# A change to a kernel

A Trainium2 kernel in raw Bass. Each change is traced through the code before it is run; then its result is given, and at the end why.

## The inputs

From the reference program:

~~~python
kernel_name = 'mk_adaln_d2_jaxref_r8_25f4c0'
~~~

The reference program's inputs, by name, type and shape:

~~~text
L0_attn_x: float32 [4, 512, 256]
L0_attn_wq: float32 [256, 256]
L0_attn_bq: float32 [256]
L0_attn_wk: float32 [256, 256]
L0_attn_bk: float32 [256]
L0_attn_wv: float32 [256, 256]
L0_attn_bv: float32 [256]
L0_attn_wo: float32 [256, 256]
L0_attn_bo: float32 [256]
L0_ffn_gate_w: float32 [256, 8]
L0_ffn_w_gate: float32 [8, 256, 176]
L0_ffn_w_up: float32 [8, 256, 176]
L0_ffn_w_down: float32 [8, 176, 256]
L0_ffn_sw_gate: float32 [256, 352]
L0_ffn_sw_up: float32 [256, 352]
L0_ffn_sw_down: float32 [352, 256]
L0_c: float32 [4, 256]
L0_wmod: float32 [256, 1536]
L1_attn_w_q: float32 [256, 2048]
L1_attn_w_kv: float32 [256, 1024]
L1_attn_w_dense: float32 [2048, 256]
L1_ffn_gate_w: float32 [32, 256]
L1_ffn_w1: float32 [32, 128, 256]
L1_ffn_w2: float32 [32, 256, 128]
L1_ffn_w3: float32 [32, 128, 256]
L1_ffn_sw1: float32 [256, 256]
L1_ffn_sw2: float32 [256, 256]
L1_ffn_sw3: float32 [256, 256]
L1_c: float32 [4, 256]
L1_wmod: float32 [256, 1536]
~~~

## The kernel

This version passes the check below. Parts that the changes do not touch are left out, as marked.

~~~python
from contextlib import ExitStack
import numpy as np
import concourse.bass as bass
from concourse import mybir
ALU = mybir.AluOpType
ACT = mybir.ActivationFunctionType
AX = mybir.AxisListType
F32 = mybir.dt.float32
F32R = mybir.dt.float32r
I32 = mybir.dt.int32
U32 = mybir.dt.uint32
P = 128
B, S, D = 4, 512, 256
KT = D // P
# ... lines 15 to 20 left out
HALF0 = H0 // 4
# ... lines 22 to 27 left out
ROW = D + 2
# ... lines 29 to 34 left out
        self.sem, self.n = sem, 0
    def up(self, by=1):
        self.n += by
        return self.sem, self.n
class Banks:
    def __init__(self, first, n):
        self.first, self.n, self.turn = first, n, 0
        self.free = {first + i: None for i in range(n)}
        self.had = {}
    def next(self):
        for _ in range(self.n):
            bank = self.first + self.turn % self.n
# ... lines 47 to 51 left out
class Kernel:
    def __init__(self, nc, ins, out, stack):
        self.nc, self.ins, self.out, self.stack = nc, ins, out, stack
        self.pe, self.dve, self.act, self.pool, self.sp = nc.tensor, nc.vector, nc.scalar, nc.gpsimd, nc.sync
# ... lines 56 to 64 left out
        self.lnw = self.sb(stack, "ln_work", [P, 5, NT])
        self.eps = self.sb(stack, "eps", [P, 1])
        self.c = self.sb(stack, "c", [P, 2, KT, B])
        self.silu_c = self.sb(stack, "silu_c", [P, 2, KT, B])
        self.gate_work = self.sb(stack, "gate_work", [P, 2, 3, 2, KT, B])
# ... lines 70 to 76 stand in the diff
            n = slot_tiles(n_exp, picked)
            self.fills += [(l, a, min(10, n - a)) for a in range(0, n, 10)]
            self.slots.append(nc.dram_tensor(f"slots{l}", (slot_tiles(n_exp, picked) * P, ROW), F32).ap())
            self.results.append(nc.dram_tensor(f"results{l}", (NT * P * picked, D), F32).ap())
    def sb(self, stack, name, shape, dtype=F32, side="left"):
        return stack.enter_context(self.nc.sbuf_tensor(name, shape, dtype, side=side))
    def sem(self, name):
        if name not in self.counts:
            self.counts[name] = Count(self.stack.enter_context(self.nc.semaphore(name)))
        return self.counts[name]
# ... lines 87 to 91 left out
    def barrier(self, but=""):
# ... lines 93 to 99 left out
def begin(k):
    sp, act, pool, ins = k.sp, k.act, k.pool, k.ins
    x_in = ins["x"].rearrange("b (t p) d -> p (b t) d", p=P)
    first, ident = k.sem("dma_x0"), k.sem("dma_ident")
    act.dma_start(k.x[:, 0:TT, :], x_in[:, 0:TT, :]).then_inc(first.sem, 16)
    x0 = first.up(16)
# ... lines 106 to 117 left out
def load_rest_of_x(k):
    sp, rest = k.sp, k.sem("dma_x")
    x_in = k.ins["x"].rearrange("b (t p) d -> p (b t) d", p=P)
    for b in range(1, B):
        tiles = slice(b * TT, (b + 1) * TT)
# ... lines 123 to 126 left out
def fill_slots(k, j, after):
    sp = k.sp
    l, lo, n = k.fills[j]
    fill = k.sem(f"dma_fill{l}")
    if lo == 0:
        sp.wait_ge(*k.empty_ready)
    sp.wait_ge(*after)
    sp.dma_start(k.slots[l][lo * P:(lo + n) * P, :].rearrange("(n p) c -> p n c", p=P),
                 k.empty[:, :].unsqueeze(1).broadcast_to([P, n, ROW])).then_inc(fill.sem, 16)
    k.slots_ready[l] = fill.up(16)
def load_modulation(k, l, part, cols, w):
    sp, ins, loaded = k.sp, k.ins, k.sem(f"dma_mod{l}{part}")
# ... lines 139 to 141 left out
    for i in range(KT):
        sp.dma_start(w[i], ins[f"wmod{l}"][i * P:(i + 1) * P, cols]).then_inc(loaded.sem, 16)
# ... lines 144 to 169 left out
    for which, j in enumerate((1, 4)):
# ... lines 171 to 189 left out
class Norm:
    def __init__(self, k, stack, tag, l, which, n_split, n_32, n_xn=2, h32=None):
        self.k, self.l, self.which, self.n_split, self.n_32 = k, l, which, n_split, n_32
        self.xn = k.sb(stack, f"xn_{tag}", [P, n_xn, D])
        if h32 is None:
            whole = k.sb(stack, f"h32_{tag}", [P, n_32, KT, S])
            h32 = [whole[:, i] for i in range(n_32)]
        self.h32 = h32
        if n_split:
            self.hh = k.sb(stack, f"h_hi_{tag}", [P, n_split, KT, S], F32R)
            self.hl = k.sb(stack, f"h_lo_{tag}", [P, n_split, KT, S], F32R)
# ... lines 201 to 204 left out
        self.turned, self.h_ready, self.split_ready = {}, {}, {}
        self.banks = {}
        self.split_free = [None] * max(n_split, 1)
        self.n_xn, self.xn_of = 0, {}
    def vector_stats(self, tiles, lo=0):
# ... lines 210 to 212 left out
        for i, tile in enumerate(tiles):
            if i == 0 or k.x_ready[tile] != k.x_ready[tiles[i - 1]]:
                dve.wait_ge(*k.x_ready[tile])
            dve.bn_stats(k.stats[:, lo + i, :], k.x[:, tile, :]).then_inc(s.sem, 1)
            s.up()
        dve.wait_ge(s.sem, s.n)
        for i in range(len(tiles)):
            dve.bn_aggr(k.mv[:, lo + i, :], k.stats[:, lo + i, :]).then_inc(s.sem, 1)
            s.up()
        self.at = slice(lo, lo + len(tiles))
# ... lines 223 to 259 left out
    def vector_xn(self, b, t, at):
# ... lines 261 to 264 left out
        dve.tensor_scalar(self.xn[:, n, :], k.x[:, b * TT + t, :], k.mv[:, at, 0:1], k.lnw[:, 4, at:at + 1],
                          ALU.subtract, ALU.mult).then_inc(self.s_xn.sem, 1)
        self.xn_of[b, t] = n, self.s_xn.up()
    def tensor_turn(self, b, t, banks):
# ... lines 269 to 274 left out
        n, ready = self.xn_of[b, t]
        pe.wait_ge(*ready)
# ... lines 277 to 281 left out
    def vector_h(self, b, banks, free=None):
# ... lines 283 to 287 left out
        for i in range(KT):
            dve.tensor_scalar(self.h32[b % self.n_32][:, i, :], k.psum[:, self.banks[b][i], :],
                              mod[:, 2 * (j + 1) + i, b:b + 1], mod[:, 2 * j + i, b:b + 1],
                              ALU.mult, ALU.add).then_inc(s.sem, 1)
            banks.free[self.banks[b][i]] = self.h_ready[b, i] = s.up()
    def scalar_h(self, b, banks):
# ... lines 294 to 296 left out
        for i in range(KT):
            act.activation(self.h32[b % self.n_32][:, i, :], k.psum[:, self.banks[b][i], :], ACT.Identity,
                           bias=mod[:, 2 * j + i, b:b + 1],
                           scale=mod[:, 2 * (j + 1) + i, b:b + 1]).then_inc(s.sem, 1)
            banks.free[self.banks[b][i]] = self.h_ready[b, i] = s.up()
    def scalar_hi(self, b):
        k, act, slot = self.k, self.k.act, b % self.n_split
        if self.split_free[slot]:
            act.wait_ge(*self.split_free[slot])
        for i in range(KT):
            act.wait_ge(*self.h_ready[b, i])
            act.activation(self.hh[:, slot, i, :], self.h32[b % self.n_32][:, i, :],
                           ACT.Copy).then_inc(self.s_hi.sem, 1)
            self.h_ready[b, i, "hi"] = self.s_hi.up()
    def gpsimd_lo(self, b):
        k, pool, slot = self.k, self.k.pool, b % self.n_split
        for i in range(KT):
            pool.wait_ge(*self.h_ready[b, i, "hi"])
            pool.tensor_tensor(self.hl[:, slot, i, :], self.h32[b % self.n_32][:, i, :], self.hh[:, slot, i, :],
                               ALU.subtract).then_inc(self.s_lo.sem, 1)
            self.split_ready[b] = self.s_lo.up()
    def tensor_half(self, b, half, n):
        k, pe = self.k, self.k.pe
        for t in range(2):
            at, ready = self.xn_of[b, 2 * half + t]
            pe.wait_ge(*ready)
# ... lines 323 to 327 left out
    def scalar_half(self, b, half, n):
# ... lines 329 to 331 left out
        for i in range(KT):
            act.activation(self.h32[b % self.n_32][:, i, 2 * half * P:(2 * half + 2) * P],
                           k.psum[:, n, 2 * i * P:(2 * i + 2) * P], ACT.Identity, bias=mod[:, 2 * j + i, b:b + 1],
                           scale=mod[:, 2 * (j + 1) + i, b:b + 1]).then_inc(s.sem, 1)
            self.h_ready[b, half] = s.up()
        return self.h_ready[b, half]
    def scalar_half_hi(self, b, half):
        act, slot, cols = self.k.act, b % self.n_split, slice(2 * half * P, (2 * half + 2) * P)
        if half == 0 and self.split_free[slot]:
            act.wait_ge(*self.split_free[slot])
        act.wait_ge(*self.h_ready[b, half])
        act.activation(self.hh[:, slot, :, cols], self.h32[b % self.n_32][:, :, cols], ACT.Copy).then_inc(self.s_hi.sem, 1)
        self.h_ready[b, half, "hi"] = self.s_hi.up()
    def gpsimd_half_lo(self, b, half):
        pool, slot, cols = self.k.pool, b % self.n_split, slice(2 * half * P, (2 * half + 2) * P)
        pool.wait_ge(*self.h_ready[b, half, "hi"])
# ... lines 348 to 353 stand in the diff
    pe, done = k.pe, k.sem("pe_yT")
    pe.wait_ge(*ready)
    for t in range(TT // 2):
        tile = half * (TT // 2) + t
        for i in range(KT):
# ... lines 359 to 362 left out
def vector_residual(k, b, half, bank, ready):
    dve, done = k.dve, k.sem("dve_x")
    lo = b * TT + half * (TT // 2)
    xs = k.x[:, lo:lo + TT // 2, :].rearrange("p t d -> p (t d)")
    dve.wait_ge(*ready)
    dve.tensor_tensor(xs, xs, k.psum[:, bank, :], ALU.add).then_inc(done.sem, 1)
    t = done.up()
    for i in range(TT // 2):
        k.x_ready[lo + i] = t
    return t
def attention0(k):
    ins, psum = k.ins, k.psum
    pe, dve, act, pool, sp = k.pe, k.dve, k.act, k.pool, k.sp
    with ExitStack() as st:
        sb = lambda name, shape, dt=F32: k.sb(st, "a0_" + name, shape, dt)
        NH, NET, NW = 3, 3, 3 * D
# ... lines 379 to 381 left out
        stk = sb("stk", [P, 2, NH, HALF0, S], F32R)
# ... lines 383 to 389 left out
        norm = Norm(k, st, "a0", 0, 0, 1, 1)
        w_hi, w_lo = sb("w_hi", [P, KT * NW], F32R), sb("w_lo", [P, KT * NW], F32R)
        rope, bias = sb("rope", [P, 3, S]), sb("bias", [P, 4])
        qk = sb("qk", [P, 2, 4, S], F32R)
# ... lines 394 to 399 left out
        s_whi, s_wlo, s_ident = k.sem("act_w_hi"), k.sem("pool_w_lo"), k.sem("act_ident")
        s_qk, s_v, s_vc, s_ropeE, s_ropeO = k.sem("pe_qk"), k.sem("pe_v"), k.sem("act_v"), k.sem("dve_rope"), k.sem("act_rope")
        s_turned, s_qkhi, s_qklo = k.sem("pool_rope"), k.sem("act_qk_hi"), k.sem("pool_qk_lo")
        s_to = [[k.sem(f"dma_qk{i}{x}") for x in range(2)] for i in range(2)]
        s_stk = [k.sem(f"dma_stk{i}") for i in range(NH)]
# ... lines 405 to 414 left out
        outs, cols = (range(4), range(4, 12)), (slice(0, 2 * D), slice(2 * D, 6 * D))
        staged = [(ins["w0_qkv"], w_hi, w_lo, c) for c in range(KT * NW // S)]
        staged += [(ins["w0_o"], wo_hi, wo_lo, c) for c in range(GROUP0 * D // S)]
        n_w = KT * NW // S
        stage_in = {}
# ... lines 420 to 426 left out
        def sync_stage(j):
            src, hi, lo, c = staged[j]
            one = k.sem(f"dma_stage{j}")
            sp.dma_start(stage(j), src[:, c * S:(c + 1) * S]).then_inc(one.sem, 16)
            stage_in[j] = one.up(16)
        def scalar_stage(j):
            src, hi, lo, c = staged[j]
            act.wait_ge(*stage_in[j])
            act.activation(hi[:, c * S:(c + 1) * S], stage(j), ACT.Copy).then_inc(s_whi.sem, 1)
            stage_in[j, "hi"] = s_whi.up()
        def gpsimd_stage(j):
            src, hi, lo, c = staged[j]
            pool.wait_ge(*stage_in[j, "hi"])
            pool.tensor_tensor(lo[:, c * S:(c + 1) * S], stage(j), hi[:, c * S:(c + 1) * S],
                               ALU.subtract).then_inc(s_wlo.sem, 1)
            stage_in[j, "lo"] = s_wlo.up()
        g = Banks(0, 8)
        load_modulation(k, 0, 0, cols[0], wmod[0])
        for j in range(n_w):
# ... lines 446 to 455 left out
        for row in (48, 112):
            pool.dma_start(stk[row:row + 2, 1].rearrange("p a b c -> p (a b c)"),
                           ins["ones"].bitcast(F32R)).then_inc(s_ones.sem, 16)
            ones_in = s_ones.up(16)
        for j in range(n_w, len(staged)):
            sync_stage(j)
        load_modulation(k, 0, 1, cols[1], wmod[1])
# ... lines 463 to 469 left out
        norm.scalar_sd()
        norm.vector_rstd()
        act.wait_ge(*k.ident_ready)
        act.activation(ident_r[:, :], k.ident[:, :], ACT.Copy).then_inc(s_ident.sem, 1)
        ident_r_ready = s_ident.up()
        for j in range(n_w):
            scalar_stage(j)
            gpsimd_stage(j)
        w_ready = stage_in[n_w - 1, "lo"]
        pool.wait_ge(*small)
        pool.tensor_scalar(bias[:, 1:2], bias[:, 1:2], HD0 ** -0.5, None, ALU.mult).then_inc(s_const.sem, 1)
        bias_ready = s_const.up()
        def tensor_bias():
            bank = g.next()
            pe.wait_ge(*small)
            for j in (n_w, n_w + 1):
                pe.wait_ge(*stage_in[j])
            if g.free[bank]:
                pe.wait_ge(*g.free[bank])
            for m in range(KT):
                for gr in range(GROUP0):
                    c = (gr % 2) * D + m * P
                    mm = pe.matmul(psum[:, bank, m:m + 1], stage(n_w + gr // 2)[:, c:c + P], bvp[:, gr:gr + 1],
# ... lines 493 to 495 left out
        def vector_bias(bank, ready):
            dve.wait_ge(*ready)
            dve.tensor_tensor(bo[:, :], bo[:, :], psum[:, bank, 0:KT], ALU.add).then_inc(s_ot.sem, 1)
            g.free[bank] = s_ot.up()
        qk_bank, qk_done, v_done, v_bank, v_ready, pv_done = {}, {}, {}, {}, {}, {}
        work_free, qk_free, oT_free = [None], [[], []], [None]
        o_ready, e_ready, hi_ready, lo_ready, written = {}, {}, {}, {}, {}
        def tensor_qk(b, i, odd):
            qk_bank[b, i, odd] = n = g.next()
            if g.free[n]:
                pe.wait_ge(*g.free[n])
            pe.wait_ge(*norm.split_ready[b])
            if (b, i, odd) == (0, 0, 0):
                pe.wait_ge(*w_ready)
            col = (2 * i + odd) * P
            for kt in range(KT):
                mm = k.mm3(psum[:, n, :], w(kt, col, col + P), norm.split(b, kt), kt == 0, kt == KT - 1)
            mm.then_inc(s_qk.sem, 1)
            qk_done[b, i, odd] = s_qk.up()
        def scalar_rope(b, i):
            n = qk_bank[b, i, 1]
# ... lines 517 to 540 left out
        def scalar_halves(b, i):
# ... lines 542 to 544 left out
            act.activation(qk[:, i, 1, :], turned(b, i)[:, 1, :], ACT.Copy).then_inc(s_qkhi.sem, 1)
            hi_ready[b, i, 1] = s_qkhi.up()
            act.wait_ge(*e_ready[b, i])
            act.activation(qk[:, i, 0, :], turned(b, i)[:, 2, :], ACT.Copy).then_inc(s_qkhi.sem, 1)
            hi_ready[b, i, 0] = s_qkhi.up()
        def gpsimd_halves(b, i):
            for odd in (1, 0):
                pool.wait_ge(*hi_ready[b, i, odd])
                pool.tensor_tensor(qk[:, i, 2 + odd, :], turned(b, i)[:, 2 - odd, :], qk[:, i, odd, :],
                                   ALU.subtract).then_inc(s_qklo.sem, 1)
                lo_ready[b, i] = s_qklo.up()
            if b:
                work_free[0] = lo_ready[b, i]
# ... lines 558 to 569 stand in the diff
            if g.free[n]:
                pe.wait_ge(*g.free[n])
            pe.wait_ge(*norm.split_ready[b])
            for j in range(2):
                t = 2 * pair + j
                for kt in range(KT):
                    mm = k.mm3(psum[:, n, j * D:(j + 1) * D], norm.split(b, kt, slice(t * P, (t + 1) * P)),
# ... lines 577 to 588 left out
                           psum[:, n, :].rearrange("p (t h c) -> p t h c", t=2, c=HD0), ACT.Copy).then_inc(s_vc.sem, 1)
            g.free[n] = v_ready[b] = s_vc.up()
        stk_in, stk_free = {}, {}
        def gpsimd_stack(half, i):
            b, slot = half // 2, half % NH
# ... lines 594 to 603 stand in the diff
        def tensor_scores(G, r):
            p, qt = divmod(r, TT)
            u = 8 * G + r
            n = 2 * (u % 2)
            if u >= 2:
# ... lines 609 to 612 left out
            if r == 0:
                pe.wait_ge(*stk_in[G // 2])
            pair = of(G, p)
            for hh in range(2):
                rows = slice(64 * hh, 64 * hh + 48)
                mm = pe.matmul(psum[:, n + hh, :], pair[rows, 0, qt * P:(qt + 1) * P], pair[rows, 1, :], start=True,
# ... lines 619 to 631 left out
        def gpsimd_ncol(G):
            pairs = ncol[:, G % 2, :, 0:2 * GROUP0].rearrange("p t (h x) -> p t h x", x=2)
            hi, lo = pairs[:, :, :, 0], pairs[:, :, :, 1]
# ... lines 635 to 639 left out
            pool.tensor_copy(hi, nmax[:, G % 2]).then_inc(s_ncol.sem, 1)
            pool.wait_ge(*s_ncol.up())
            pool.tensor_tensor(lo, nmax[:, G % 2], hi, ALU.subtract).then_inc(s_ncol.sem, 1)
# ... lines 643 to 661 left out
        def gpsimd_nmax(G):
            pool.wait_ge(*nrow_ready[G])
            for p in range(2):
                pair = of(G, p)
                for hh in range(2):
                    row = 2 * (2 * p + hh)
                    pool.dma_start(pair[64 * hh + 48:64 * hh + 50, 0, :],
                                   nrow[row:row + 2, G % 2, :]).then_inc(s_nmax[G % 2].sem, 16)
                    nmax_in[G] = s_nmax[G % 2].up(16)
        sT_done, e_done = {}, {}
        def tensor_turned(G, r, hh):
            kt, p = divmod(r, 2)
            u = 2 * (8 * G + r) + hh
            if u >= 2:
                pe.wait_ge(*e_done[u - 2])
            else:
                pe.wait_ge(*g_first.free[4 + hh])
# ... lines 679 to 682 left out
            pair, rows = of(G, p), slice(64 * hh, 64 * hh + 50)
            pe.matmul(psum[:, 4 + hh, :], pair[rows, 1, kt * P:(kt + 1) * P], pair[rows, 0, :], start=True,
# ... lines 685 to 688 left out
        def scalar_exp(G, r, hh):
            kt, p = divmod(r, 2)
            u, n = 2 * (8 * G + r) + hh, TT * G + kt
            if u == 0:
                act.wait_ge(*stage_in[len(staged) - 1, "lo"])
                act.wait_ge(*lo_ready[0, 1])
            if n >= NET and p == 0 and hh == 0:
                act.wait_ge(*pv_done[n - NET])
            act.wait_ge(*sT_done[u])
            act.activation(et[:, n % NET, 2 * p + hh, :], psum[:, 4 + hh, :], ACT.Exp).then_inc(s_e.sem, 1)
# ... lines 699 to 747 left out
        def gpsimd_ctx(G):
            gr = G % GROUP0
            pool.wait_ge(*ctxhi_done[G])
            pool.tensor_tensor(ctx[:, 1, gr, :], ctx32, ctx[:, 0, gr, :], ALU.subtract).then_inc(s_ctxlo.sem, 1)
            ctx_ready[G] = s_ctxlo.up()
        o_bank, o_done, ot_done, y_bank, y_done = {}, {}, {}, {}, {}
        def tensor_out(b, m):
# ... lines 755 to 757 left out
            if (b, m) == (0, 0):
                pe.wait_ge(*stage_in[len(staged) - 1, "lo"])
            pe.wait_ge(*ctx_ready[GROUP0 * b + GROUP0 - 1])
            for gr in range(GROUP0):
                c = slice(gr * D + m * P, gr * D + (m + 1) * P)
# ... lines 763 to 784 left out
        first = g.next()
        modulated = tensor_modulation(k, 0, 0, outs[0], wmod[0], first, None)
        pe.wait_ge(*k.ident_ready)
        for n in range(TT):
            norm.vector_xn(0, n, n)
            norm.tensor_turn(0, n, g)
            if n == 1:
# ... lines 792 to 798 stand in the diff
        for half in range(2):
            tensor_v(0, half)
        for i in range(2):
            scalar_rope(0, i)
            vector_rope(0, i)
# ... lines 804 to 806 left out
        for j in range(n_w, len(staged)):
            scalar_stage(j)
            gpsimd_stage(j)
        for half in range(2):
            scalar_v(0, half)
        for half in range(2):
# ... lines 813 to 815 left out
        first = g.next()
        modulated = tensor_modulation(k, 0, 1, outs[1], wmod[1], first, g.free[first])
# ... lines 818 to 821 left out
        g.free[first] = vector_modulation(k, 0, outs[1], first, modulated)
        h_bank, h_turned, h_done, hi_done, half_ready = {}, {}, {}, {}, {}
        def tensor_rows(b, half):
# ... lines 825 to 827 left out
            for t in range(2):
                at, ready = norm.xn_of[b, 2 * half + t]
                pe.wait_ge(*ready)
# ... lines 831 to 835 left out
        def scalar_rows(b, half):
            n, s, cols = h_bank[b, half], k.sem("act_h"), slice(half * 2 * P, (half + 1) * 2 * P)
            if half == 0:
                act.wait_ge(*lo_of_split[b - 1])
                act.wait_ge(*norm.split_free[0])
            act.wait_ge(*h_turned[b, half])
            for i in range(KT):
                act.activation(norm.h32[0][:, i, cols], psum[:, n, i * 2 * P:(i + 1) * 2 * P], ACT.Identity,
                               bias=k.mod[0][:, i, b:b + 1], scale=k.mod[0][:, 2 + i, b:b + 1]).then_inc(s.sem, 1)
                late.free[n] = h_done[b, half] = s.up()
        def scalar_rows_hi(b, half):
            cols = slice(half * 2 * P, (half + 1) * 2 * P)
# ... lines 848 to 853 stand in the diff
            pool.tensor_tensor(norm.hl[:, 0, :, cols], norm.h32[0][:, :, cols], norm.hh[:, 0, :, cols],
                               ALU.subtract).then_inc(norm.s_lo.sem, 1)
            lo_of_split[b] = norm.split_ready[b] = norm.s_lo.up()
        lo_of_split = {0: norm.split_ready[0]}
        NG = B * H0 // GROUP0
        PER_BATCH = 8 * H0 // GROUP0
        NCOL_AT, NT_AT, EXP_AT, PV_AT, CTX_AT = 8, 9, 13, 16, 23
        OUT_AT, BACK_AT, LAST_AT = (53, 55), (61, 69), ((52, 54), (56, 58))
        late = Banks(7, 1)
# ... lines 863 to 871 stand in the diff
            for G in range(NG):
                r, rest = divmod(s - 8 * G - at, every)
                if 0 <= r < n and rest == 0:
                    yield G, r
        def tensor(s):
# ... lines 877 to 886 left out
            for b, half in ahead(s, ROWS_AT):
                tensor_rows(b, half)
            for b, j in ahead(s, QK_AT):
                tensor_qk(b, j // 2, 1 - j % 2)
            for b, half in ahead(s, V_AT):
                tensor_v(b, half)
            for b in range(B):
                d = s - PER_BATCH * b
                out_at, back_at = LAST_AT if b == B - 1 else (OUT_AT, BACK_AT)
                if d in out_at:
                    tensor_out(b, out_at.index(d))
                if d in back_at:
                    tensor_back(b, back_at.index(d))
        def vector(s):
            for G, r in groups(s, 0, 8):
# ... lines 902 to 907 stand in the diff
                vector_sums(G)
            for G, r in groups(s, CTX_AT + 2):
                vector_ctx(G)
            for b in range(B):
                d = s - PER_BATCH * b - 1
# ... lines 913 to 917 left out
        def scalar(s):
# ... lines 919 to 925 left out
            for b, half in ahead(s, ROWS_AT):
                scalar_rows(b, half)
            for b, half in ahead(s, tuple(d + 1 for d in ROWS_AT)):
                scalar_rows_hi(b, half)
            for b, i in ahead(s, (QK_AT[0] + 1, QK_AT[2] + 1)):
                scalar_rope(b, i)
            for b, i in ahead(s, (QK_AT[1] + 2, QK_AT[3] + 2)):
                scalar_halves(b, i)
            for b, half in ahead(s, tuple(d + 1 for d in V_AT)):
# ... lines 935 to 941 stand in the diff
                gpsimd_ncol(G)
            for G, r in groups(s, NT_AT + 1):
                gpsimd_nmax(G)
            for G, r in groups(s, CTX_AT):
                gpsimd_normalise(G)
            for G, r in groups(s, CTX_AT + 4):
# ... lines 948 to 954 stand in the diff
                sync_to(b, i)
# ... lines 956 to 962 stand in the diff
            gpsimd(s)
            sync(s)
class Front:
    def __init__(self, k, stack, l, n_exp, picked):
        self.k, self.l, self.E, self.picked = k, l, n_exp, picked
        E = n_exp
# ... lines 969 to 983 left out
        self.turned, self.h_ready, self.lg, self.lg_done, self.max_done = ({} for _ in range(5))
        self.exp_done, self.mask_ready, self.count, self.count_done, self.counted = ({} for _ in range(5))
        self.slots_ready, self.weights_done, self.nat_done, self.row_ready, self.end_ready, self.sent = ({} for _ in range(6))
    N_WORK = staticmethod(lambda E: 6 * TT * E + TT * 8 + P + KT * E)
    def work(self, room, rows):
        E, N = self.E, TT * self.E
# ... lines 990 to 995 left out
        self.before = room[:, a + TT * 8:a + TT * 8 + P]
        self.gate_w = room[:, a + TT * 8 + P:a + TT * 8 + P + KT * E].rearrange("p (k e) -> p k e", e=E)
        self.rows, self.rows_free = rows, [None] * len(rows)
        self.s_send = [self.k.sem(f"dma_send{i}") for i in range(len(rows))]
    def sync_load(self):
        k, sp = self.k, self.k.sp
        sp.dma_start(self.gate_w, k.ins[f"router{self.l}"]).then_inc(self.s_load.sem, 16)
        self.s_load.up(16)
        sp.dma_start(self.before, k.ins["before"]).then_inc(self.s_load.sem, 16)
# ... lines 1005 to 1016 left out
    def tensor_rows(self, b, t, norm, outs):
        pe = self.k.pe
        n, ready = norm.xn_of[b, t]
        pe.wait_ge(*ready)
# ... lines 1021 to 1023 left out
        norm.xn_free[n] = self.turned[b, t] = norm.s_xT.up()
    def scalar_rows(self, b, t, cols, srcs, h):
        act, mod, s = self.k.act, self.k.mod[self.l], self.s_h
        act.wait_ge(*self.turned[b, t])
        for i in range(KT):
            act.activation(h[:, i, cols], srcs[i], ACT.Identity, bias=mod[:, 6 + i, b:b + 1],
                           scale=mod[:, 8 + i, b:b + 1]).then_inc(s.sem, 1)
            self.h_ready[b] = s.up()
        return self.h_ready[b]
    def tensor_router(self, b, out, h):
# ... lines 1034 to 1036 left out
        pe.wait_ge(*self.h_ready[b])
# ... lines 1038 to 1137 left out
    def vector_tiles_of(self, b):
# ... lines 1139 to 1149 left out
        else:
            then(v, v.tensor_tensor(delta, new, old, ALU.subtract))
    def tile_ends(self, v, b):
        then, E, prefix = self.then, self.E, self.prefix
        end, first = self.ends[:, b, :], self.per[:, 1, :]
# ... lines 1155 to 1164 left out
        then(v, v.tensor_tensor(first, end, prefix[:, 0, E:2 * E], ALU.subtract))
    def vector_earlier(self, b):
        dve, then, wide, tmp = self.k.dve, self.then, self.wide, self.two[:, :, 0, :]
        first, shift, last_end, old = (self.per[:, i, :] for i in (1, 2, 3, 6 - b % 2))
        self.begin(dve)
        if b:
            then(dve, dve.tensor_tensor(shift, first, old, ALU.subtract))
            then(dve, dve.tensor_tensor(tmp, self.key, wide(old), ALU.is_lt))
            then(dve, dve.tensor_tensor(first, last_end, first, ALU.subtract))
            then(dve, dve.tensor_tensor(tmp, tmp, wide(first), ALU.mult))
    def vector_shift(self, b):
        dve, then, wide, key, tmp = self.k.dve, self.then, self.wide, self.key, self.two[:, :, 0, :]
        first, shift = self.per[:, 1, :], self.per[:, 2, :]
        self.begin(dve)
        then(dve, dve.tensor_tensor(key, key, wide(shift if b else first), ALU.add))
# ... lines 1180 to 1216 left out
    def tensor_natural(self, b, t, outs, h):
        pe = self.k.pe
        pe.wait_ge(*self.h_ready[b])
# ... lines 1220 to 1223 left out
    def scalar_natural(self, b, t, pieces):
        act, r = self.k.act, (b * TT + t) % len(self.rows)
# ... lines 1226 to 1228 left out
        for src, at, n in pieces:
            act.activation(self.rows[r][:, :, at:at + n], src.unsqueeze(1).broadcast_to([P, self.picked, n]),
# ... lines 1231 to 1233 left out
    def gpsimd_copies(self, b, t, row, ready):
        pool, r = self.k.pool, (b * TT + t) % len(self.rows)
        if self.rows_free[r]:
            pool.wait_ge(*self.rows_free[r])
        pool.wait_ge(*ready)
        pool.tensor_copy(self.rows[r][:, :, 0:D], row.unsqueeze(1).broadcast_to([P, self.picked, D])
                         ).then_inc(self.s_copies.sem, 1)
        self.copied[b, t] = self.row_ready[b, t] = self.s_copies.up()
    def gpsimd_place(self, b, t):
        pool, s, r = self.k.pool, self.s_copies, (b * TT + t) % len(self.rows)
        pool.wait_ge(*self.weights_done[b])
        pool.tensor_copy(self.rows[r][:, :, D].bitcast(I32), self.result_of[:, b * TT + t, :]).then_inc(s.sem, 1)
        s.up()
        pool.tensor_copy(self.rows[r][:, :, D + 1], self.weight[:, t, :]).then_inc(s.sem, 1)
        self.end_ready[b, t] = s.up()
    def vector_place(self, b, t):
        dve, s, r = self.k.dve, self.s_ends, (b * TT + t) % len(self.rows)
        if self.rows_free[r]:
            dve.wait_ge(*self.rows_free[r])
        dve.tensor_copy(self.rows[r][:, :, D].bitcast(I32), self.result_of[:, b * TT + t, :]).then_inc(s.sem, 1)
        s.up()
        dve.tensor_copy(self.rows[r][:, :, D + 1], self.weight[:, t, :]).then_inc(s.sem, 1)
        self.end_ready[b, t] = s.up()
    def gpsimd_rows(self, b, t):
        k, pool, T = self.k, self.k.pool, b * TT + t
        r = T % len(self.rows)
# ... lines 1260 to 1265 left out
        for j in range(self.picked):
            pool.indirect_dma_start(k.slots[self.l][:, :],
                                    bass.IndirectOffsetOnAxis(ap=self.slot_of[:, T, j:j + 1], axis=0),
                                    self.rows[r][:, j, :], None).then_inc(self.s_send[r].sem, 16)
# ... lines 1270 to 1281 left out
class Weights1:
    def __init__(self, k, stack):
        self.k = k
        sb = lambda name, shape, dt=F32: k.sb(stack, "a1_" + name, shape, dt)
        self.kv = [sb(f"wkv_{x}", [P, KT * 2 * G1 * HD1], F32R) for x in ("hi", "lo")]
        self.q = [sb(f"wq_{x}", [P, KT * H1 * HD1], F32R) for x in ("hi", "lo")]
# ... lines 1288 to 1294 left out
        self.loaded, self.hi, self.lo = {}, {}, {}
    def add_dense(self, wd):
        self.chunks += [(self.k.ins["w1_d"], wd, c) for c in range(H1 * D // 512)]
    def sync_load(self, j):
        sp, (src, halves, c) = self.k.sp, self.chunks[j]
        if j >= 2:
            sp.wait_ge(*self.lo[j - 2])
        sp.dma_start(self.stage[:, j % 2, :], src[:, c * 512:(c + 1) * 512]).then_inc(self.s_in[j % 2].sem, 16)
        self.loaded[j] = self.s_in[j % 2].up(16)
    def scalar_hi(self, j):
        act, (src, halves, c) = self.k.act, self.chunks[j]
# ... lines 1306 to 1308 left out
        self.hi[j] = self.s_hi.up()
    def gpsimd_lo(self, j):
        pool, (src, halves, c) = self.k.pool, self.chunks[j]
        pool.wait_ge(*self.hi[j])
        pool.tensor_tensor(halves[1][:, c * 512:(c + 1) * 512], self.stage[:, j % 2, :],
                           halves[0][:, c * 512:(c + 1) * 512], ALU.subtract).then_inc(self.s_lo.sem, 1)
        self.lo[j] = self.s_lo.up()
def attention1(k, weights, norm, gate_rows, front):
    ins, psum = k.ins, k.psum
    pe, dve, act, pool, sp = k.pe, k.dve, k.act, k.pool, k.sp
    with ExitStack() as st:
# ... lines 1320 to 1339 left out
        def tensor_kv(b, j):
            (is_v, i), kt = divmod(j // KT, TT), j % KT
            if kt == 0:
# ... lines 1343 to 1345 left out
                pe.wait_ge(*norm.split_ready[b])
                if (b, j) == (0, 0):
                    pe.wait_ge(*weights.lo[n_early - 1])
            n = kv_bank[b, is_v, i]
            if is_v:
                c = kt * NKV + G1 * HD1
                mm = k.mm3(psum[:, n, :], norm.split(b, kt, slice(i * P, (i + 1) * P)), pair(wkv, c, c + G1 * HD1),
# ... lines 1353 to 1359 left out
        def scalar_k(b, i):
# ... lines 1361 to 1364 left out
            k_ready[b, i, "hi"] = s_khi.up()
        def vector_k(b, i):
            dve.wait_ge(*k_ready[b, i, "hi"])
            dve.tensor_tensor(kT[:, i, 1, :], psum[:, kv_bank[b, 0, i], :], kT[:, i, 0, :],
                              ALU.subtract).then_inc(s_klo.sem, 1)
# ... lines 1370 to 1409 left out
        wd += [sb(f"wd_{x}", [P, H1 * D], F32R) for x in ("hi", "lo")]
        q = sb("q", [P, 2, 2, S], F32R)
        et = sb("et", [P, TT * (TT + 1), P])
        front.work(weights.stage[:, :, :].rearrange("p a b -> p (a b)"),
                   [sb("rows", [P, K1, ROW])[:, :, :]])
# ... lines 1415 to 1435 left out
        def scalar_q(b, h):
# ... lines 1437 to 1441 left out
            q_done[b, h, "hi"] = s_qhi.up()
        def vector_q(b, h):
            dve.wait_ge(*q_done[b, h, "hi"])
            dve.scalar_tensor_tensor(q[:, h % 2, 1, :], psum[:, q_bank[b, h], :], -SCALE1, q[:, h % 2, 0, :],
                                     ALU.mult, ALU.subtract).then_inc(s_qlo.sem, 1)
            g.free[q_bank[b, h]] = q_ready[b, h] = s_qlo.up()
        ROUTER, COUNT, h32 = 32, 40, norm.h32[0]
        s_done, max_done, e_done, norm_done, turn_done, et_done = {}, {}, {}, {}, {}, {}
        et_free = [None] * 2
        def columns(i, qt):
            first, by = (qt + 1, TT + 1) if i == 0 else (15 - 5 * qt, TT + 2)
            return et[:, first:first + by * qt + 1:by, :]
        def order(i, kt, qt):
            return kt if i == 0 else qt - kt
        def queries(i, kt):
            first = 6 * kt + 1 if i == 0 else 15 - 5 * kt
            return et[:, first:first + TT - kt, :].rearrange("p q i -> p (q i)")
        def place(u):
            return u // U, u // TT % H1, u % TT
        def tensor_scores(u):
# ... lines 1462 to 1469 left out
            if b and u % U == ROUTER:
                front.tensor_router(b - 1, psum[:, n, S - TT * E1:S], h32)
# ... lines 1472 to 1556 left out
        def vector_ctx(b, h):
            dve.wait_ge(*chi_done[b, h])
            dve.tensor_tensor(ctx[:, h % 2, 1, :], psum[:, pv_bank[b, h], :], ctx[:, h % 2, 0, :],
                              ALU.subtract).then_inc(s_clo.sem, 1)
            g.free[pv_bank[b, h]] = ctx_ready[b, h] = s_clo.up()
        def tensor_out(b, h, m):
# ... lines 1563 to 1566 left out
            if (b, h, m) == (0, 0, 0):
                pe.wait_ge(*weights.lo[n_all - 1])
# ... lines 1569 to 1598 left out
        def tensor_front_rows(b, half):
            n = take(("rows", b, half))
            for t in range(2):
                front.tensor_rows(b, 2 * half + t, norm, turned_rows(n, t))
        def scalar_front_rows(b, half):
            n = front_bank["rows", b, half]
            if half == 0 and b + 2 < B:
                act.wait_ge(*norm.split_ready[b + 2])
# ... lines 1607 to 1609 left out
            g.free[n] = front.scalar_rows(b, 2 * half + 1, slice(2 * half * P, (2 * half + 2) * P),
                                          [psum[:, n, 2 * i * P:(2 * i + 2) * P] for i in range(KT)], h32)
        def sync_keep(b):
            sp.wait_ge(*front.h_ready[b])
            sp.dma_start(k.kept[1, b], h32).then_inc(s_keep.sem, 16)
            kept[b] = s_keep.up(16)
        def tensor_front_natural(b, half):
            n = take(("natural", b, half))
            for t in range(2):
                front.tensor_natural(b, 2 * half + t, [psum[:, n, t * D + i * P:t * D + (i + 1) * P] for i in range(KT)], h32)
# ... lines 1620 to 1631 left out
            norm.tensor_half(b, half, take(("norm", b, half)))
        def scalar_rows(b, half):
            n = front_bank["norm", b, half]
            if half == 0:
                act.wait_ge(*norm.split_ready[b - 1])
# ... lines 1637 to 1649 left out
        NORM_AT, ROWS_AT, NATURAL_AT = (1, 5), (25, 29), (45, 61)
# ... lines 1651 to 1653 left out
        def tensor(s):
# ... lines 1655 to 1657 left out
            if 1 <= w < B and d in ROWS_AT:
                tensor_front_rows(w - 1, ROWS_AT.index(d))
# ... lines 1660 to 1686 left out
        def vector(s):
# ... lines 1688 to 1713 left out
            if d == 20:
                norm.at = slice(TT if w < B - 2 else 2 * TT, 3 * TT if w else 2 * TT)
# ... lines 1716 to 1760 left out
        def scalar(s):
# ... lines 1762 to 1764 left out
            if 1 <= w < B and d in ROWS_AT:
                scalar_front_rows(w - 1, ROWS_AT.index(d))
# ... lines 1767 to 1792 left out
            j, odd = divmod(s - DENSE_AT, 2)
            if 0 <= j < n_all - n_early and not odd:
                weights.scalar_hi(n_early + j)
        def gpsimd(s):
# ... lines 1797 to 1799 left out
            j, odd = divmod(s - DENSE_AT, 2)
            if 0 <= j < n_all - n_early and not odd:
                weights.gpsimd_lo(n_early + j)
# ... lines 1803 to 1815 left out
        def sync(s):
            j, odd = divmod(s - DENSE_AT + 2, 2)
            if 2 <= j < n_all - n_early and not odd:
                weights.sync_load(n_early + j)
            if s == 40:
                sp.wait_ge(*weights.lo[n_all - 1])
                front.sync_load()
            w, d = batch_of(s)
            if 1 <= w < B and d == ROWS_AT[1] + 1:
# ... lines 1825 to 1827 left out
        DENSE_AT, FIRST = -3, -8
        first_fill = [l for l, lo, n in k.fills].index(1)
# ... lines 1830 to 1836 left out
def mixture(k, l, n_exp, picked, hid, gate_rows, front, done, wmod=None, weights1=None, next_norm=None,
            normed=None):
    ins, psum = k.ins, k.psum
    pe, dve, act, pool, sp = k.pe, k.dve, k.act, k.pool, k.sp
# ... lines 1841 to 1848 left out
    with outer:
        sb = lambda name, shape, dt=F32: k.sb(outer, f"m{l}_" + name, shape, dt)
        norm = Norm(k, outer, f"m{l}", l, 1, 0, B, n_xn=TT, h32=normed)
# ... lines 1852 to 1862 left out
        NX, NY, NI = 5, 4, 16
        s_xs, s_to = [k.sem(f"dma_xs{i}") for i in range(NX)], k.sem("dve_to")
# ... lines 1865 to 1872 left out
        with route:
            rb = lambda name, shape, dt=F32: k.sb(route, f"r{l}_" + name, shape, dt)
            room, rows = rb("room", [P, Front.N_WORK(E)]), rb("rows", [P, TT, picked, ROW])
            front.work(room, [rows[:, t] for t in range(TT)])
# ... lines 1877 to 1883 left out
            for b in range(done):
                sp.dma_start(norm.h32[b], k.kept[l, b]).then_inc(s_kept[b].sem, 16)
                kept_in[b] = s_kept[b].up(16)
            if wmod is not None:
                load_modulation(k, l + 1, 0, slice(0, 6 * D), wmod)
# ... lines 1889 to 1897 left out
            def tensor_router(b):
# ... lines 1899 to 1901 left out
                front.h_ready[b] = norm.h_ready[b, KT - 1]
                front.tensor_router(b, psum[:, n, 0:TT * E], norm.h32[b])
# ... lines 1904 to 1912 left out
            def tensor_natural(b, half):
# ... lines 1914 to 1916 left out
                for j in range(2):
                    outs = [psum[:, n, j * D + i * P:j * D + (i + 1) * P] for i in range(KT)]
                    front.tensor_natural(b, 2 * half + j, outs, norm.h32[b])
# ... lines 1920 to 1963 left out
            def tensor_shared_up(b, c):
# ... lines 1965 to 1970 left out
                for x in range(2):
                    if up_banks.free[n[x]]:
                        pe.wait_ge(*up_banks.free[n[x]])
                    for i in range(KT):
                        at_ = i * 2 * HS + x * HS + a
                        mm = pe.matmul(psum[0:m, n[x], :], w[:, at_:at_ + m], norm.h32[b][:, i, :], start=(i == 0),
# ... lines 1977 to 2022 left out
            def gpsimd_fin(b, pair):
                lo = b * TT + 2 * pair
                xv = k.x[:, lo:lo + 2, :].rearrange("p t d -> p (t d)")
                pool.wait_ge(*fin_ready[b, pair])
                pool.tensor_tensor(xv, xv, fin[:, pair, :], ALU.add).then_inc(s_x.sem, 1)
                fin_done[b, pair] = k.x_ready[lo] = k.x_ready[lo + 1] = s_x.up()
            def vector_fin_x(b, pair):
                lo = b * TT + 2 * pair
                xv = k.x[:, lo:lo + 2, :].rearrange("p t d -> p (t d)")
                dve.wait_ge(*fin_ready[b, pair])
                dve.tensor_tensor(xv, xv, fin[:, pair, :], ALU.add).then_inc(s_xd.sem, 1)
                k.x_ready[lo] = k.x_ready[lo + 1] = s_xd.up()
# ... lines 2035 to 2046 left out
            def vector_to(i):
# ... lines 2048 to 2051 left out
                dve.tensor_copy(to[:, i % NI, :].bitcast(I32), xs[:, i % NX, D:ROW].bitcast(I32)).then_inc(s_to.sem, 1)
# ... lines 2053 to 2178 left out
            NATURAL, TOP, COUNT, PLACES, ROWS = (1, 2, 4, 5, 5) if done == 0 else (2, 2, 3, 3, 4)
# ... lines 2180 to 2240 left out
            def vector(s):
# ... lines 2242 to 2282 left out
                if s == SL - 3 and wmod is not None:
                    n, ready = at["next"]
# ... lines 2285 to 2379 left out
class Combine:
# ... lines 2381 to 2388 left out
    def load(self, queue, t):
# ... lines 2390 to 2393 left out
        rows = slice(t * P * self.picked, (t + 1) * P * self.picked)
# ... lines 2395 to 2522 left out
~~~

## The check

Each version is built for the chip and then run in the instruction-level simulator with its race detector on. The run must end, and the outputs must be finite and agree with the reference within bounds. A version can fail by a data race, a semaphore race, a deadlock, NaN or inf, wrong values, a read of memory that it has not written, or a refusal by the build. The simulator fills memory that was never written with NaN and refuses most reads of bytes that still belong to an earlier tile.

## Change 1, to the kernel above

~~~diff
--- before.py
+++ after.py
@@ -70,7 +70,7 @@
         self.empty = self.sb(stack, "empty", [P, ROW])
         self.x_ready = {}
         self.silu_ready, self.mod_ready, self.gate_ready = {}, {}, {}
-        self.stacks = nc.dram_tensor("stacks", (B, 2, 2, 2, 6, P // 4, S), F32).ap()
+        self.stacks = nc.dram_tensor("stacks", (B, 2, 2, 2, 4, P // 4, S), F32).ap()
         self.kept = nc.dram_tensor("kept", (2, B, P, KT, S), F32).ap()
         self.slots, self.results, self.fills, self.slots_ready = [], [], [], {}
         for l, (n_exp, picked) in enumerate(((E0, K0), (E1, K1))):
@@ -348,6 +348,12 @@
         pool.tensor_tensor(self.hl[:, slot, :, cols], self.h32[b % self.n_32][:, :, cols], self.hh[:, slot, :, cols],
                            ALU.subtract).then_inc(self.s_lo.sem, 1)
         self.split_ready[b] = self.s_lo.up()
+    def vector_lo(self, b, cols, ready):
+        dve, slot, s = self.k.dve, b % self.n_split, self.k.sem("dve_h_lo")
+        dve.wait_ge(*ready)
+        dve.tensor_tensor(self.hl[:, slot, :, cols], self.h32[b % self.n_32][:, :, cols], self.hh[:, slot, :, cols],
+                          ALU.subtract).then_inc(s.sem, 1)
+        self.split_ready[b] = s.up()
     def split(self, b, i, cols=slice(0, S)):
         return self.hh[:, b % self.n_split, i, cols], self.hl[:, b % self.n_split, i, cols]
 def tensor_residual(k, yT, half, bank, ready):
@@ -558,12 +564,11 @@
         def sync_to(b, i):
             sp.wait_ge(*lo_ready[b, i])
             for half in range(2):
-                for rows, lo, n in (((0, 0, 4), (4, 0, 2)), ((0, 0, 2), (2, 0, 4)))[i]:
-                    for hh in range(2):
-                        first = 64 * hh + 32 * half
-                        sp.dma_start(k.stacks[b, i, half, hh, rows:rows + n].rearrange("x r s -> r x s"),
-                                     qk[first:first + 32, i, lo:lo + n, :].bitcast(F32)).then_inc(s_to[i][half].sem, 16)
-                        written[b, i, half] = s_to[i][half].up(16)
+                for hh in range(2):
+                    first = 64 * hh + 32 * half
+                    sp.dma_start(k.stacks[b, i, half, hh].rearrange("x r s -> r x s"),
+                                 qk[first:first + 32, i, :, :].bitcast(F32)).then_inc(s_to[i][half].sem, 16)
+                    written[b, i, half] = s_to[i][half].up(16)
             qk_free[i] = [written[b, i, half] for half in range(2)]
         def tensor_v(b, pair):
             v_bank[b, pair] = n = g.next()
@@ -594,10 +599,12 @@
             if half >= NH and i == 0:
                 pool.wait_ge(*stk_free[half - NH])
             pool.wait_ge(*written[b, i, half % 2])
-            for hh in range(2):
-                src = k.stacks[b, i, half % 2, hh].bitcast(F32R).rearrange("k (i p) s -> (k i) p s", p=HALF0)
-                pool.dma_start(stk[64 * hh:64 * hh + 48, i, slot], src).then_inc(s_stk[slot].sem, 16)
-                stk_in[half] = s_stk[slot].up(16)
+            for row, n in (((0, 4), (32, 2)), ((0, 2), (16, 4)))[i]:
+                for hh in range(2):
+                    src = k.stacks[b, i, half % 2, hh, 0:n].bitcast(F32R).rearrange("k (i p) s -> (k i) p s", p=HALF0)
+                    first = 64 * hh + row
+                    pool.dma_start(stk[first:first + 8 * n, i, slot], src).then_inc(s_stk[slot].sem, 16)
+                    stk_in[half] = s_stk[slot].up(16)
         s_done, max_done, ncol_ready, nT_bank, nT_done, nrow_ready, nmax_in = ({} for _ in range(7))
         def of(G, p):
             return stk[:, :, (G // 2) % NH, 2 * (G % 2) + p]
@@ -792,7 +799,7 @@
                 g.free[first] = vector_modulation(k, 0, outs[0], first, modulated)
         norm.vector_h(0, g)
         norm.scalar_hi(0)
-        norm.gpsimd_lo(0)
+        norm.vector_lo(0, slice(0, S), norm.h_ready[0, KT - 1, "hi"])
         for i in range(2):
             for odd in (1, 0):
                 tensor_qk(0, i, odd)
@@ -848,6 +855,9 @@
             act.wait_ge(*h_done[b, half])
             act.activation(norm.hh[:, 0, :, cols], norm.h32[0][:, :, cols], ACT.Copy).then_inc(norm.s_hi.sem, 1)
             hi_done[b, half] = norm.s_hi.up()
+        def vector_rows_lo(b, half):
+            norm.vector_lo(b, slice(half * 2 * P, (half + 1) * 2 * P), hi_done[b, half])
+            lo_of_split[b] = norm.split_ready[b]
         def gpsimd_rows_lo(b, half):
             cols = slice(half * 2 * P, (half + 1) * 2 * P)
             pool.wait_ge(*hi_done[b, half])
@@ -863,9 +873,10 @@
         late.free[7] = g.free[7]
         g_first, g = g, late
         XN_AT, ROWS_AT, QK_AT, V_AT = (-3, -2, 1, 2), (-1, 3), (7, 11, 15, 19), (13, 27)
+        SOONER = 8
         def ahead(s, at):
             for b in range(1, B):
-                d = s - PER_BATCH * (b - 1)
+                d = s - PER_BATCH * (b - 1) + (SOONER if b == 1 else 0)
                 if d in at:
                     yield b, at.index(d)
         def groups(s, at, n=1, every=1):
@@ -902,6 +913,9 @@
                 vector_max(G, r)
             for b, n in ahead(s, XN_AT):
                 norm.vector_xn(b, n, b * TT + n)
+            for b, half in ahead(s, tuple(d + 2 for d in ROWS_AT)):
+                if b == 1:
+                    vector_rows_lo(b, half)
             for b, i in ahead(s, (QK_AT[1] + 1, QK_AT[3] + 1)):
                 vector_rope(b, i)
             for G, r in groups(s, CTX_AT):
@@ -935,7 +949,8 @@
                 scalar_v(b, half)
         def gpsimd(s):
             for b, half in ahead(s, tuple(d + 2 for d in ROWS_AT)):
-                gpsimd_rows_lo(b, half)
+                if b > 1:
+                    gpsimd_rows_lo(b, half)
             for b, i in ahead(s, (QK_AT[1] + 3, QK_AT[3] + 3)):
                 gpsimd_halves(b, i)
             for G, r in groups(s, NCOL_AT):
@@ -948,7 +963,7 @@
                 gpsimd_ctx(G)
             for b, i in ahead(s, (19, 26)):
                 gpsimd_stack(2 * b, i)
-            for b, i in ahead(s, (29, 30)):
+            for b, i in ahead(s - SOONER if s < PER_BATCH else s, (29, 30)):
                 gpsimd_stack(2 * b + 1, i)
         def sync(s):
             for b, i in ahead(s, (QK_AT[1] + 4, QK_AT[3] + 4)):
@@ -956,7 +971,7 @@
             j, rest = divmod(s - 12, 24)
             if rest == 0 and 0 <= j < len(k.fills) and k.fills[j][0] == 0:
                 fill_slots(k, j, s_done[s])
-        for s in range(XN_AT[0], PER_BATCH * B + 31):
+        for s in range(XN_AT[0] - SOONER, PER_BATCH * B + 31):
             tensor(s)
             vector(s)
             scalar(s)
~~~

### Trace

1. The diff, hunk by hunk.
 - `stacks` goes from 6 to 4 in its fifth dimension (DRAM).
 - `Norm.vector_lo` is new: DVE writes `hl`, reads `h32` and `hh`, and increments the new semaphore `dve_h_lo`.
 - `sync_to` issues one DMA per (half, hh) over all four `qk` planes, on `s_to`.
 - `gpsimd_stack` issues four DMAs per call into `stk`, on `s_stk`.
 - Batch 0's low half moves from Pool to DVE.
 - `vector_rows_lo` is defined.
 - `SOONER = 8` moves batch 1's steps in `ahead`.
 - `vector(s)` calls `vector_rows_lo` for b == 1, and `gpsimd(s)` keeps b > 1.
 - The odd stacks at (29, 30) use a corrected step, and the loop begins at `XN_AT[0] - SOONER` = -11.

2. Layout of the stacked operands. Old i = 0 held planes 0,1,2,3 and then 0,1; old i = 1 held 0,1 and then 0,1,2,3. The new DRAM copy holds planes 0..3 once. The gather for i = 0 uses (row 0, n 4) and (row 32, n 2), filling rows 0..31 with planes 0..3 and 32..47 with 0,1. For i = 1, (0, 2) fills 0..15 with 0,1 and (16, 4) fills 16..47 with 0..3. These are the old orders.

3. Shapes. The old destination had 48 rows for 6 planes, so 8 rows per plane. A plane has P // 4 = 32 rows, so `(i p)` splits as 8 by HALF0 = 4 and H0 = 16. The new `first:first + 8 * n` gives 32 or 16 rows of [4, S], equal to `(k i) p s`. The last ends are 64 + 48 = 112, clear of the `ones` and nmax rows at 48:50 and 112:114. In `sync_to` both sides are [32, 4, S], with partitions in dim 0. Is any stacks byte read unwritten? All four planes are written for each (b, i, half, hh), so no.

4. Semaphore values. `s_to[i][half]` now gains 32 per batch, and `written` holds the value after the second hh. `s_stk[slot]` gains 64 per call and 128 per half; `stk_in[half]` ends at the full sum. The Trainium skill's DMA page warns that DMAs sharing a semaphore are only complete at the full sum; the sum is what is waited for. Can batch 1's increments on `s_to` meet batch 0's wait? `sync_to(1, i)` waits `lo_ready[1, i]`, produced by Pool after its batch 0 stack waits, if those calls sit before the loop. Lines 813 to 815 are left out, but scores at s = 0 need `stk_in[0]`, set only there. Slot 0 is reused by half 3 behind `stk_free[0]`.

5. `vector_lo` for batch 0. DVE wrote `h32` itself in `vector_h`; is the read-back ordered? It waits for `h_ready[0, KT - 1, "hi"]`. ScalarE incremented that after waiting for `h_ready[0, 0]` and `h_ready[0, 1]`, and it has strict FIFO, so both h32 writes and both hh writes are covered. Operands: two SBUF fp32/fp32r inputs starting at partition 0, SBUF output. The same quadrant for both inputs avoids the hang described in the Trainium skill's VectorE page. The kernel already has DVE write F32R (`vector_k`).

6. Consumers of batch 0's low half. `tensor_qk` waits `norm.split_ready[0]`, now the `dve_h_lo` value 1, and separately `w_ready` for the Pool-written weights, so the lost Pool wait is not what guarded `w_lo`. `lo_of_split = {0: norm.split_ready[0]}` runs after the call and takes the same pair.

7. `vector_rows_lo` for batch 1. `d = s + 8`, so `ROWS_AT` falls at s = -9 and -5, hi at -8 and -4, lo at -7 and -3. `hi_done[1, half]` exists one step earlier. The values are 2 and 3, and `split_ready[1]` is 3 before `tensor_qk(1, ...)` at s = -1. WAR on `hl`: ScalarE waits `split_free[0]` in `scalar_rows(1, 0)` before the hi it signals, so PE's batch 0 reads are finished. h32's overwrite is behind `lo_of_split[0]`.

8. Changeover to batch 2. `scalar_rows(2, 0)` at s = 31 waits `lo_of_split[1]` = (`dve_h_lo`, 3), covering both DVE subtractions, and then `split_free[0]` from `tensor_v(1, 1)` at s = 27 - 8 = 19. Pool's `gpsimd_rows_lo(2, 0)` at s = 33 follows `hi_done[2, 0]`, so its write to `hl` follows DVE's. `norm.s_lo` starts from zero there consistently, since value and semaphore come from one Count.

9. Negative steps. `groups` needs 0 <= r, false below s = 0. For b = 2, d = s - 32, no early hits. In `sync`, `0 <= j` blocks s = -12-like values. At s = -11 `vector_xn(1, 0, 4)` is first in the loop; it was also first at s = -3, with nothing between, so the statistics it needs were already required before the loop.

10. Batch 1 chain: QK at s = -1, 3, 7, 11; rope on ScalarE at 0 and 8; DVE rope at 4 and 12; halves on ScalarE at 5 and 13; Pool halves at 6 and 14; `sync_to` at 7 and 15; `gpsimd_stack(2, i)` at 11 and 18. Each `written` exists before its stack. Half 2 has slot 2, which has no earlier owner, so skipping `stk_free` is right. ScalarE's waits on `qk_free` are in left-out lines and are not altered.

11. Odd stacks. For s < 32, `ahead(s - 8, ...)` gives b = 1 d = s, hence s = 29 and 30, as before; b = 2 gives s - 40, no hit. For s >= 32, b = 1 has d >= 40, no second hit; b = 2 hits at 61 and 62. `stk_free[0]` is thus taken at the old step.

12. Single bank 7 in `late`. Could moving batch 1 interleave badly with the groups? Groups repeat every 8 steps and the shift is 8, so each batch 1 action keeps its phase against the group actions; only G changes or disappears. PE's first use at s = -9 waits `late.free[7] = g.free[7]`, signalled by work emitted earlier. DVE's wait at s = -7 needs ScalarE, which needs PE's batch 0 V, all emitted earlier. No cycle appears.

13. Memory reuse. `scalar_exp` at u == 0 waits for the last staged low half and `lo_ready[0, 1]`, so `et` shares bytes with staging and batch 0's turned data. Batch 1's `scalar_v` (now s = 6, formerly 14) and halves (s = 5, formerly 13) now precede that wait at s = 13. Does either destination share those bytes? The `qk` reuse has `qk_free`, and turned data for b > 0 is tracked by its own `work_free`. The allocation of v and of the work area is in left-out lines, so this remains open. ScalarE's first batch 1 rope was at s = 8, already before the wait, which suggests that the work area is separate.

14. Weighing. Layout, counts, the DVE substitution and the step arithmetic all close. The riskiest new access is DVE's write of `hl` for batch 1, closed by `act.wait_ge(*norm.split_free[0])` ahead of `hi_done`. What remains is hidden aliasing under the earlier V and rope writes, a possible race but not a shown one. The forecast is a pass.

Verdict before the run: it passes the check (chance of passing: 82 in 100).

### Result

The version failed with a data race.

~~~text
RaceCondition: Single-core race (core 0)
READ(a0_w_lo) without proper synchronization with prior op WRITE(a0_w_lo) which is Pool instruction #13, but this READ is only synchronized with Pool instructions through #5.
Prior Instruction I-107 :  PL TensorTensor wait:S[act_w_hi]>=1 out=[dt.float32r@a0_w_lo_set:[[1536, 128], [1, 512]]] in=[dt.float32@a0_et_set+3072:[[6144, 128], [1, 512]], dt.float32r@a0_w_hi_set:[[1536, 128], [1, 512]]] op=AluOpType.subtract  update:S[pool_w_lo]++1
Current Instruction I-164 :  PE Matmult out=[dt.float32@psum_set+1536:[[4096, 128], [1, 512]]] in=[dt.float32r@h_hi_a0_set:[[1024, 128], [1, 512]], dt.float32r@a0_w_lo_set+128:[[1536, 128], [1, 128]]] start_tensor_calc=False stop_tensor_calc=False tile_size=(128, 128) tile_position=(0, 0) 
~~~

## Trying a fix

PE's I-164 reads `a0_w_lo+128` while the only Pool work it is ordered after ends at #5; the write, I-107, is Pool #13, the first `gpsimd_stage`. Offset 128 is `col = (2 * i + odd) * P` for i = 0, odd = 1. The calls run `for odd in (1, 0)`, so `tensor_qk(0, 0, 1)` comes first, but the wait for `w_ready` sits under `(0, 0, 0)`, one call too late. Before the change `norm.split_ready[0]` was a Pool count whose subtraction followed all `n_w` weight stages in Pool order, and so covered them. The line `norm.vector_lo(0, ...)` makes it a DVE count, which covers none. A repair can make the first call wait for `w_ready`; correcting the guard keeps the subtraction on DVE. The printed first-use guards `(b, j) == (0, 0)`, `(b, m) == (0, 0)` and `(b, h, m) == (0, 0, 0)` show no such reversed order.

~~~diff
--- before.py
+++ after.py
@@ -512,5 +512,5 @@
                 pe.wait_ge(*g.free[n])
             pe.wait_ge(*norm.split_ready[b])
-            if (b, i, odd) == (0, 0, 0):
+            if (b, i, odd) == (0, 0, 1):
                 pe.wait_ge(*w_ready)
             col = (2 * i + odd) * P
~~~

The first query-key call now waits until Pool has counted all `n_w` subtractions, and every later PE read follows in queue order. Pool reaches that count without anything from this call, so no cycle arises and no count changes. The remaining risk is another use that leaned on the old Pool count, such as `bias` in the rope, whose wait for `bias_ready` is likely in left-out lines, or aliasing under batch 1's earlier steps. A pass is likelier than not. Chance of passing: 82 in 100.

The patched version passed the check.

The patched version passed in the simulator and was not run on a chip. The patch cures the fault and keeps the subtraction on DVE. PE gives up only a start of the first group before the last of the three chunks is ready. The forecast's doubts about `bias` and aliasing guessed at left-out lines. The cause's list of guards is weaker than it reads: for `(b, j) == (0, 0)` and `(b, h, m) == (0, 0, 0)` the calling loops are not printed.

## Why change 1 failed

A semaphore wait on a compute instruction's increment also orders the compute that its engine finished before it. `norm.gpsimd_lo(0)` stood after the weight stages in Pool's order, so that count protected the weights by accident while the explicit guard stood on the wrong call.

A chip could be harmed: the Trainium skill's overview says engines synchronise only through semaphores, so PE may read `w_lo` before Pool writes it.

The trace in hindsight. Step 6 went wrong. It said `tensor_qk` waits "separately `w_ready` for the Pool-written weights, so the lost Pool wait is not what guarded `w_lo`". It took the conditional wait to come first and never ran the loop `for odd in (1, 0)`, printed as context in the diff itself. Step 14's claim that the DVE substitution closes falls with it. Step 5 checked only the new instruction's own operands, not what the removed Pool increment had covered. The aliasing left open in step 13 is unchanged in the patched version, which passed the simulator; that says nothing more about a chip.

To carry over. When an operation moves to another engine, take each wait on its old increment and list the earlier writes and reads of the old engine it covered. For a one-time guard under a condition, run the call loop to see whether the guarded trip is really the first.
